# A change to a kernel

A Trainium2 kernel in raw Bass. Each change is traced through the code before it is run; then its result is given, and at the end why.

## The inputs

The reference program's inputs, by name, type and shape:

~~~text
x: float32 [4096, 128]
adj: float32 [4096, 4096]
L0_gnn_h0: float32 [4096, 128]
L0_gnn_a: float32 [256, 1]
L0_gnn_temp: float32 [5]
L1_gnn_weight: float32 [128, 128]
L1_gnn_bias: float32 [128]
L2_gnn_gcn_w: float32 [128, 128]
L2_gnn_gcn_b: float32 [128]
L2_gnn_ln_g: float32 [128]
L2_gnn_ln_b: float32 [128]
L2_gnn_w_in: float32 [128, 512]
L2_gnn_conv_w: float32 [256, 4]
L2_gnn_conv_b: float32 [256]
L2_gnn_w_xp: float32 [256, 40]
L2_gnn_w_dt: float32 [8, 256]
L2_gnn_b_dt: float32 [256]
L2_gnn_A_log: float32 [256, 16]
L2_gnn_D_skip: float32 [256]
L2_gnn_w_out: float32 [256, 128]
L3_gnn_W: float32 [128, 128]
L3_gnn_B: float32 [128]
~~~

## The kernel

This version passes the check below. Parts that the changes do not touch are left out, as marked.

~~~python
from contextlib import ExitStack
import concourse.bass as bass
from concourse import mybir
ALU = mybir.AluOpType
ACT = mybir.ActivationFunctionType
AX_X = mybir.AxisListType.X
F32, BF16, F16 = mybir.dt.float32, mybir.dt.bfloat16, mybir.dt.float16
F8, U8, I32 = mybir.dt.float8e4, mybir.dt.uint8, mybir.dt.int32
RMAX = bass.bass_isa.ReduceOp.max
P = 128
N = 4096
D = 128
NT = N // P
BANK = 512
COLS = D + 3
# ... lines 16 to 28 left out
NCH = N // T
TB = T // BANK
# ... lines 31 to 56 left out
def build(nc, A, out):
    ctx = ExitStack()
    with ctx:
# ... lines 60 to 64 left out
        y1 = sb("y1", [P, NT, 2 * COLS], F16)
        y2 = sb("y2", [P, NT, 2 * COLS], F16)
        y1b = sb("y1b", [P, NT, 2 * D], F16)
        y2b = sb("y2b", [P, NT, 2 * D], F16)
        f2row = sb("f2row", [P, N + 4], F32)
        adjt = sb("adjt", [P, 2, N], F32)
        s1r = sb("s1r", [P, 2, N], BF16)
        s1T = sb("s1T", [P, 2, N], F8)
        s2T = sb("s2T", [P, 2, N], F8)
        mT = sb("mT", [P, 2, N], F8)
        idf = sb("idf", [P, P], F32)
        idb = sb("idb", [P, P], BF16)
        ones = sb("ones", [P, P], F32)
        acol = sb("acol", [P, 2], F32)
# ... lines 79 to 95 left out
        f12 = sb("f12", [P, NT, 2], F32)
# ... lines 97 to 99 left out
        Ea2 = sb("Ea2", [P, NT], F32)
        Eb2 = sb("Eb2", [P, NT], F32)
        EE = sb("EE", [P, 2, NT], F32)
        EE2 = sb("EE2", [P, 2, NT], F32)
        Es = sb("Es", [P, 2, NT], F32)
        Es2 = sb("Es2", [P, 2, NT], F32)
        cnt = sb("cnt", [P, 3, NT], F32)
        deg = sb("deg", [P, NT], F32)
        dinv = sb("dinv", [P, NT], F32)
        dsc = sb("dsc", [P, NT], F32)
        rden = sb("rden", [P, NT], F32)
        rsum = sb("rsum", [P, NT], F32)
        k2 = sb("k2", [P, NT], F32)
        g1 = sb("g1", [P, NT], F32)
        g2 = sb("g2", [P, NT], F32)
        sc = sb("sc", [P, 48], F32)
        stat = sb("stat", [P, 4], F32)
        red = sb("red", [P, 4], F32)
        room = sb("room", [P, 4 * COLS + 2 * D + 2 * P], F32)
        ta = room[:, 0:4 * COLS].rearrange("p (k n) -> p k n", k=2)
        xn = room[:, 4 * COLS:4 * COLS + 2 * D].rearrange("p (k d) -> p k d", k=2)
        xTt = room[:, 4 * COLS + 2 * D:].rearrange("p (k d) -> p k d", k=2)
        tails = sb("tails", [P, 4 * COLS], F32)
        tb2 = tails[:, :].rearrange("p (k n) -> p k n", k=2)
        tb = tails[:, 0:2 * COLS]
        h0t = tails[:, 2 * COLS:2 * COLS + 2 * D].rearrange("p (k d) -> p k d", k=2)
        tc = sb("tc", [P, 8], F32)
        tp = sb("tp", [P, 2, 8], F32)
        bn6 = sb("bn6", [P, 6], F32)
        mv = sb("mv", [P, 2], F32)
        bn8 = sb("bn8", [P, TPC, 6], F32)
        mv8 = sb("mv8", [P, TPC, 2], F32)
        rstd8 = sb("rstd8", [P, TPC], F32)
        nb8 = sb("nb8", [P, TPC], F32)
        rstd = sb("rstd", [P, 2], F32)
        state = sb("state", [P, NH * DS], F32)
        flag = sb("flag", [P, 1], I32)
        W3, b3row = ones, a2rep
        outt = xn
        tops = adjt[:, :, :].rearrange("p a n -> p (a n)").bitcast(BF16).rearrange("p (a n w) -> p a n w", a=2, w=2)[:, :, :, 1]
        s1w, s2w, mw = (m[:, :, :].rearrange("p a n -> p (a n)").bitcast(I32).rearrange("p (a n) -> p a n", a=2) for m in (s1T, s2T, mT))
        over = [s1r[:, :, :].rearrange("p a n -> p (a n)").bitcast(F8).rearrange("p (b i) -> p b i", i=BANK),
                f2row[:, 0:N].bitcast(F8).rearrange("p (b i) -> p b i", i=BANK)]
# ... lines 143 to 149 stand in the diff
        HEAD = NT - 4
        BURSTS = {6: 3, 10: 3, 13: 2, 16: 2}
        ONES = NT - sum(BURSTS.values())
        loads = lambda st: 16 * (NT // NM) if st == "d" else 0
        def burst(k):
            ns = list(BURSTS.values())
            return ONES + sum(ns[:k]), ns[k]
        def several_at(k):
            lo, hi = CHECK["d"]
            n = burst(k)[1]
            return adjt[:, k % 2, 0:n * (hi - lo)].rearrange("p (t n) -> p t n", t=n)
        cwrow = s1r[:, 0, 0:2 * DI * KC].bitcast(F32)
        PS = ctx.enter_context(nc.psum_tensor("PS", [P, 8, BANK], F32))
        stS = nc.dram_tensor("scratch_s1T", [NT, P, N], U8).ap()
        stM = nc.dram_tensor("scratch_mT", [NT, P, N], U8).ap()
        f1d = nc.dram_tensor("scratch_f1", [1, N], F32).ap()
        f2d = nc.dram_tensor("scratch_f2", [1, N], F32).ap()
        bcd = nc.dram_tensor("scratch_bc", [2 * DS, N], F32).ap()
        h2T = f2row
        xT = feat[:, :, :].rearrange("p t d -> p (t d)")
        adj_rows = A["adj"].rearrange("(t p) n -> t p n", p=P)
        h0_rows = A["L0_gnn_h0"].rearrange("(t p) d -> t p d", p=P)
        out_rows = out.rearrange("(t p) d -> t p d", p=P)
        out_tiles = out.rearrange("(t p) d -> p t d", p=P)
        S = {n: sem(n) for n in (
            "pad", "s_f2d", "s_f1d", "f1_0", "f1_1", "s_flag", "s_x0", "s_x1", "s_x2", "s_x3", "s_a", "s_w1", "s_w", "s_id", "s_tr0", "s_xT", "s_f", "s_fc", "s_red", "s_ex", "s_exd", "s_y0", "s_y0a", "s_init",
            "v_chain", "t_chain", "a_chain", "g_chain", "p_w",
            "adj0", "adj1", "a_c", "a_s1", "a_adjT", "a_adjE", "a_s2", "a_prod", "a_ta", "a_tail", "a_feat", "a_low", "a_spl", "a_stS0", "a_stS1", "a_stM0", "a_stM1",
            "b_ldS0", "b_ldS1", "b_ldM0", "b_ldM1", "b_h0", "b_h1", "b_s2", "z_chk", "chk_adj0", "chk_adj1", "b_prod", "z_ta", "z_var", "z_std", "b_x1", "b_xTp", "b_xTe", "b_y", "b_hi", "b_tail", "b_low", "b_cp", "b_q", "b_own", "b_hs",
            "cd_ldM0", "cd_ldM1", "cd_ldM2", "cd_ldM3", "c_tail", "c_prod", "c_x", "c_xTp", "c_xTe", "c_y", "c_hi", "c_low", "c_cp",
            "d_tail", "d_more", "d_prod", "d_x", "d_xTp", "d_xTe",
            "m_x", "m_u", "m_z", "m_sz", "m_dbc", "m_dbcE", "m_dt", "m_sp", "m_dtu", "m_dtE", "m_dts", "m_dtc", "m_lp", "m_bcS", "m_B0", "m_B1", "m_B2", "m_B3", "m_C0", "m_C1", "m_C2", "m_C3", "m_r",
            "m_dA", "m_dBu", "m_h", "m_st", "m_hC", "m_y", "m_yg", "m_yo", "m_o", "m_var", "m_std", "m_x3", "m_out", "m_s0",
            "e_hC", "e_y", "e_yg", "e_yo", "e_var", "e_std", "e_r", "e_x3")}
        S.update({"g_" + n: sem("g_" + n) for n in ("bar", "in", "adj", "ask", "did", "rows", "tr", "trE", "prod", "end",
                                                    "hx", "hT", "hE", "px", "pT", "pE", "py", "fin", "std", "out")})
        before = lambda st: NT * "bcd".index(st)
        def passed(eng):
            eng.sem_inc(S["pad"], 1)
        def rows(ap):
            return ap.rearrange("p a n -> p (a n)").bitcast(F32)[:, 0:4 * T].rearrange("p (k t) -> p k t", t=T)
        u4, dt4 = rows(y1b[:, :, :]), rows(y2b[:, :, :])
        dtu4 = feat[:, :, :].rearrange("p t d -> p (t d)").rearrange("p (k t) -> p k t", t=T)
        sz4 = y1[:, :, :].rearrange("p t d -> p (t d)")[:, 0:8 * T].bitcast(F32).rearrange("p (k t) -> p k t", t=T)
# ... lines 194 to 201 left out
        hh = y2[:, :, :].rearrange("p t d -> p (t d)")[:, 0:8 * T].bitcast(F32).rearrange("p (k t) -> p k t", t=T)
# ... lines 203 to 228 left out
        cols = [slice(b * BANK, (b + 1) * BANK) for b in range(TB)]
# ... lines 230 to 253 left out
        def skips(v):
            for h in range(NH):
                v.tensor_scalar(skip[:, h, :], idf[:], dskip[:, h:h + 1], None, ALU.mult).then_inc(S["m_s0"], 1)
# ... lines 257 to 300 left out
        def mamba_pe(p, c0, part=None):
# ... lines 302 to 306 left out
            def ahead(k, c, a):
                u_, b = halves(u4, a), k % TB
                if k < 16:
# ... lines 310 to 315 left out
                    ins = p.matmul(PS[:, front(h) + b, :], wtap[:, tap, h * P:(h + 1) * P], h2T[:, bass.ds(a * T + (b * BANK + tap), BANK)], start=(tap == 0), stop=(tap == KC - 1))
                    if k % 8 == 7:
                        ins.then_inc(S["m_x"], 1)
                elif k < 20:
# ... lines 320 to 324 left out
                    ins = p.matmul(PS[:, front(h) + b, :], win[:, DI + h * P:DI + (h + 1) * P], h2T[:, bass.ds(a * T + (b * BANK + KC - 1), BANK)], start=True, stop=True)
                    if b == TB - 1:
                        ins.then_inc(S["m_z"], 1)
                elif k < 22:
                    if b == 0:
                        p.wait_ge(S["m_sz"], c * NH + NH)
                    for h in range(NH):
                        ins = p.matmul(PS[0:DTR + 2 * DS, front(0) + b, :], wxp[:, h, :], half(u4, a, h)[:, b * BANK:(b + 1) * BANK], start=(h == 0), stop=(h == NH - 1))
                    if b == TB - 1:
                        ins.then_inc(S["m_dbc"], 1)
                elif k >= 24:
# ... lines 336 to 344 left out
                    for n, term in enumerate(terms):
                        ins = p.matmul(PS[:, FRONT + b, :], idf[:], term[:, b * BANK:(b + 1) * BANK], start=(n == 0), stop=(n == 3))
                    if b == TB - 1:
                        ins.then_inc(S["m_dts"], 1)
                else:
# ... lines 350 to 354 left out
                    for b in range(TB):
                        ins = p.matmul(PS[:, front(h) + b, :], wdt[:, h * P:(h + 1) * P], dbcs[0:DTR, b * BANK:(b + 1) * BANK], start=True, stop=True)
                    ins.then_inc(S["m_dt"], 1)
            def steps(c, a, lo, hi, more, hooks={}):
                for i in range(lo, hi):
# ... lines 360 to 363 left out
                    if n == 0:
                        p.wait_ge(S["m_yg"], c * NH + (CR["m_yg"] + h))
                        passed(p)
                        for b in range(TB):
                            p.matmul(PS[:, sums_at(h) + b, :], skip[:, h, :], half(u4, a, h)[:, b * BANK:(b + 1) * BANK], start=True, stop=False)
                    last = not more and i == PER - 1
                    if last:
                        p.wait_ge(S["e_hC"], 2 if c0 else 1)
                        p.matmul(PS[:, sums_at(h), :], idf[:], hC[i % NHC][:, cols[0]], start=False, stop=True).then_inc(S["e_y"], 1)
                    p.wait_ge(S["m_hC"], c * PER + (CR["m_hC"] + i + 1))
                    for b in range(1 if last else 0, TB):
                        ins = p.matmul(PS[:, sums_at(h) + b, :], idf[:], hC[i % NHC][:, b * BANK:(b + 1) * BANK], start=False, stop=(n == DS - 1))
# ... lines 376 to 403 left out
        def mamba_scalar(s, ch, c0, part=None):
            front = [bank2(FRONT if part is None else FRONT - TB + TB * h) for h in range(NH)]
            def ahead(k, c, a):
# ... lines 407 to 418 left out
                elif k == 4:
# ... lines 420 to 422 left out
                    s.activation(dbcs, front[0][0:DTR + 2 * DS, :], ACT.Copy).then_inc(S["m_dbcE"], 1)
# ... lines 424 to 434 left out
                elif k >= 13:
# ... lines 436 to 438 left out
                    s.activation(half(dt4, a, h), front[h], ACT.Copy).then_inc(S["m_dtc"], 1)
# ... lines 440 to 666 left out
        def general_sync(q):
            q.dma_start(xs[:, :, :], A["x"].rearrange("(t p) d -> p t d", p=P)).then_inc(S["g_in"], 16)
            q.dma_start(f2row[:, 0:N], f2d[0].partition_broadcast(P)).then_inc(S["g_in"], 16)
# ... lines 670 to 687 left out
        def general_pe(p):
            def product(m):
                with p.Fori(0, NT) as it:
                    p.wait_ge(S["g_rows"], it + (1 + m * NT))
                    for g in range(8):
                        if g >= 2:
                            p.wait_ge(S["g_trE"], it * 8 + (8 * m * NT + g - 1))
                        for k in range(4):
                            j = 4 * g + k
                            src = A0 if m in (CONV, GCN) else A1
                            ins = p.transpose(PS[:, 4 + g % 2, k * P:(k + 1) * P], src[:, j * P:(j + 1) * P], idf[:])
# ... lines 699 to 703 left out
                    if m == GCN:
                        p.wait_ge(S["g_hx"], it + 1)
                        p.transpose(PS[:, 6, 0:P], xn[:, 0, :], idf[:]).then_inc(S["g_hT"], 1)
            def project(k, W):
                with p.Fori(0, NT) as t:
                    p.wait_ge(S["g_px"], t + (1 + k * NT))
                    p.transpose(PS[:, 4, 0:P], xn[:, 0, :], idf[:]).then_inc(S["g_pT"], 1)
# ... lines 711 to 722 left out
        def general_scalar(s, ch):
            def product(m):
                with s.Fori(0, NT) as it:
# ... lines 726 to 740 left out
                    for g in range(8):
                        s.wait_ge(S["g_tr"], it * 8 + (8 * m * NT + g + 1))
                        s.activation(GT[:, g * BANK:(g + 1) * BANK], PS[:, 4 + g % 2, :], ACT.Copy).then_inc(S["g_trE"], 1)
# ... lines 744 to 749 left out
            def project(k):
                with s.Fori(0, NT) as t:
                    s.wait_ge(S["g_pT"], t + (1 + k * NT))
                    s.activation(xTt[:, 0, :], PS[:, 4, 0:P], ACT.Copy).then_inc(S["g_pE"], 1)
# ... lines 754 to 766 left out
        def general_vector(v, ct, norm):
            row = lambda ap, t: ap[:, bass.ds(t, 1), :].rearrange("p o d -> p (o d)")
            z = tb[:, 0:D]
            def product(m):
                asks = [0]
                with v.Fori(0, NT) as it:
# ... lines 773 to 781 left out
                    if m in (KEYS1, KEYS2):
# ... lines 783 to 786 left out
                        ct(v.tensor_scalar(A1, f2row[:, 0:N], f12[:, bass.ds(it, 1), 0], None, ALU.add))
# ... lines 788 to 899 left out
                first = min(stop, -(-start // per) * per)
                full = first + (stop - first) // per * per
                for it in range(start, first):
                    step(it, it % per, it)
                if full > first:
                    with eng.Fori(0, (full - first) // per) as i:
                        for k in range(per):
                            step(i * per + (first + k), k, None)
                for it in range(full, stop):
                    step(it, it % per, it)
                if stop in at:
                    at[stop]()
                start = stop
            if ended is not None:
                ended()
            for it in range(n, n + lag):
                step(it, it % per, it)
        @block.sync
        def _(q):
            x_rows = A["x"].rearrange("(t p) d -> p t d", p=P)
            q.dma_start(xTt[0:2, 0, :], A["L0_gnn_a"].rearrange("(k d) o -> k (d o)", k=2)).then_inc(S["s_a"], 16)
            for k in range(4):
                q.dma_start(xs[:, 8 * k:8 * k + 8, :], x_rows[:, 8 * k:8 * k + 8, :]).then_inc(S[f"s_x{k}"], 16)
            q.dma_start(W1[:], A["L1_gnn_weight"]).then_inc(S["s_w1"], 16)
            q.dma_start(Wg[:], A["L2_gnn_gcn_w"]).then_inc(S["s_w1"], 16)
            q.dma_start(adjt[:, 0, :], adj_rows[0]).then_inc(S["adj0"], 16)
            q.dma_start(cwrow, A["L2_gnn_conv_w"].rearrange("e k -> (e k)").partition_broadcast(P)).then_inc(S["s_w"], 16)
            q.dma_start(win[:], A["L2_gnn_w_in"]).then_inc(S["s_w"], 16)
            n_w = 0
            for dst, src in (
                (coe[:], A["L0_gnn_temp"].partition_broadcast(P)),
                (b1row[:], A["L1_gnn_bias"].partition_broadcast(P)),
                (bgrow[:], A["L2_gnn_gcn_b"].partition_broadcast(P)),
                (lng[:], A["L2_gnn_ln_g"].rearrange("(p o) -> p o", o=1)),
                (lnb[:], A["L2_gnn_ln_b"].rearrange("(p o) -> p o", o=1)),
                (convb[:], A["L2_gnn_conv_b"].rearrange("(h p) -> p h", p=P)),
                (wxp[:], A["L2_gnn_w_xp"].rearrange("(h p) n -> p h n", p=P)),
                (wdt[:], A["L2_gnn_w_dt"]),
                (bdt[:], A["L2_gnn_b_dt"].rearrange("(h p) -> p h", p=P)),
                (Aneg[:], A["L2_gnn_A_log"].rearrange("(h p) n -> p h n", p=P)),
                (dskip[:], A["L2_gnn_D_skip"].rearrange("(h p) -> p h", p=P)),
                (wout[:], A["L2_gnn_w_out"].rearrange("(h p) n -> p h n", p=P)),
            ):
# ... lines 943 to 951 stand in the diff
            for it in range(NT):
                par = it % 2
                if it + 2 < NT:
                    q.wait_ge(S["a_adjT"], 4 * (it + 1))
                    q.dma_start(adjt[:, par, :], adj_rows[it + 2]).then_inc(S[f"adj{par}"], 16)
                if it % 4 == 0 and it // 4 + 2 < NG:
                    q.wait_ge(S["a_c"], it + 4)
                    group(it // 4 + 2)
                q.wait_ge(S["a_adjE"], 4 * (it + 1))
                q.dma_start(stM[it], mT[:, par, :].bitcast(U8)).then_inc(S[f"a_stM{par}"], 16)
                q.wait_ge(S["a_s1"], it + 1)
                q.dma_start(stS[it], s1T[:, par, :].bitcast(U8)).then_inc(S[f"a_stS{par}"], 16)
            for par in range(2):
                q.wait_ge(S[f"a_stS{par}"], 16 * NT // 2)
                q.wait_ge(S[f"a_stM{par}"], 16 * NT // 2)
            def entries(st, it, par, static):
                if static is None or static >= 2:
                    q.wait_ge(S["z_chk"], it + (before(st) - 1))
                elif st == "b":
                    q.wait_ge(S["a_adjT"], 4 * NT)
                else:
                    q.wait_ge(S["z_chk"], before(st) - 1 + static)
                passed(q)
                lo, hi = CHECK[st]
                q.dma_start(adjt[:, par, PLACE[st]:PLACE[st] + hi - lo], adj_rows[bass.ds(it, 1), :, lo:hi].rearrange("o p n -> (o p) n")).then_inc(S[f"chk_adj{par}"], 16)
            def several(k):
                first, n = burst(k)
                if k == 0:
                    q.wait_ge(S["z_chk"], before("d"))
                elif k >= 2:
                    q.wait_ge(S["d_more"], k - 1)
                passed(q)
                lo, hi = CHECK["d"]
                q.dma_start(several_at(k), adj_rows[first:first + n, :, lo:hi].rearrange("t p n -> p t n")).then_inc(S[f"adj{k % 2}"], 16)
            def step(it, par, static):
                entries("b", it, par, static)
                if static is None or static >= 2:
                    q.wait_ge(S["b_prod"], it - 1)
                else:
                    q.wait_ge(S["a_prod"], NT - 1 + static)
                    q.wait_ge(S["a_s2"], NT - 1 + static)
                passed(q)
                q.dma_start(s1T[:, par, :].bitcast(U8), stS[bass.ds(it, 1)].rearrange("o p n -> (o p) n")).then_inc(S[f"b_ldS{par}"], 16)
                q.dma_start(mT[:, par, :].bitcast(U8), stM[bass.ds(it, 1)].rearrange("o p n -> (o p) n")).then_inc(S[f"b_ldM{par}"], 16)
                if static == 0:
                    q.wait_ge(S["a_feat"], NT)
                if static is None or static >= 2:
                    q.wait_ge(S["b_q"], it - 1)
                passed(q)
                q.dma_start(h0t[:, par, :], h0_rows[bass.ds(it, 1)].rearrange("o p d -> (o p) d")).then_inc(S[f"b_h{par}"], 16)
            tiles(q, step)
            for st, prev in (("c", "b"), ("d", "c")):
                def step(it, par, static):
                    if static is None or static < NT:
                        if static is None or static >= NM:
                            q.wait_ge(S[st + "_prod"], it - (NM - 1))
                        elif st == "d":
                            q.wait_ge(S["c_prod"], NT - (NM - 1) + static)
                        elif static < 2:
                            q.wait_ge(S["b_s2"], NT - 1 + static)
                        else:
                            q.wait_ge(S["b_prod"], NT - 3 + static)
                        passed(q)
                        q.dma_start(masks4[par].bitcast(U8), stM[bass.ds(it, 1)].rearrange("o p n -> (o p) n")).then_inc(S[f"cd_ldM{par}"], 16)
                    if (static is None or static >= 2) and singly[0]:
                        entries(st, it - 2, par % 2, None if static is None else static - 2)
                singly = [True]
                def ended():
                    singly[0] = False
                if st == "d":
                    hooks = between(SYNC_D, lambda k: mamba_sync(q, 0, k))
                    hooks.update({it: (lambda k: lambda: several(k))(k) for k, it in enumerate(SYNC_BURSTS)})
                    hooks[ONES + 2] = ended
                    tiles(q, step, lag=2, per=NM, at=hooks)
                else:
                    tiles(q, step, lag=2, per=NM)
            mamba_sync(q, 0)
            q.wait_ge(S["m_out"], CR["m_out"] + 16 * (NCH + 1))
            q.wait_ge(S["s_f2d"], 16)
            if_general(q, general_sync)
        @block.tensor
        def _(p):
            p.wait_ge(S["s_id"], 4)
            p.wait_ge(S["s_a"], 16)
            p.transpose(PS[:, 3, BANK - 2:BANK], xTt[0:2, 0, :], idf[0:2, 0:2]).then_inc(S["s_a"], 1)
            def scores(b):
# ... lines 1038 to 1046 stand in the diff
                if g >= 3:
                    p.wait_ge(S["s_xT"], g - 2)
                for k in range(4):
                    ins = p.transpose(PS[:, g % 3, k * P:(k + 1) * P], xs[:, 4 * g + k, :], idf[:])
                ins.then_inc(S["s_tr0"], 1)
                if g >= 1:
                    scores(g - 1)
            scores(7)
# ... lines 1055 to 1068 stand in the diff
                if new:
                    p.wait_ge(S[f"adj{par}"], 16 * (it // 2 + 1) if static is not None else 16 * (it - par) // 2 + 16)
                def turned(g):
                    if not new:
                        return
                    if static != 0:
                        p.wait_ge(S["a_adjE"], 4 * it + (g - 3))
                    bank = PS[:, 4 + g, :].bitcast(BF16)
                    for k in range(8):
                        j = 8 * g + k
                        ins = p.transpose(bank[:, k * P:(k + 1) * P], tops[:, par, j * P:(j + 1) * P], idb[:])
                    ins.then_inc(S["a_adjT"], 1)
                turned(0)
                turned(1)
                for g in range(4):
                    if old:
                        if static == 1:
                            p.wait_ge(S["s_y0"], 8 * g + 8)
                        if g == 0:
                            p.wait_ge(S["a_s1"], it)
                            if static is None or static >= 3:
                                p.wait_ge(S["a_tail"], it - 2)
                            passed(p)
                        for j in range(8 * g, 8 * g + 8):
                            p.matmul(PS[:, 2 * op, 0:2 * COLS], s1T[:, op, j * P:(j + 1) * P], y1[:, j, :], start=(j == 0), stop=(j == NT - 1))
                    if g < 2:
                        turned(g + 2)
                if old:
                    p.wait_ge(S["a_s2"], it)
                    passed(p)
                    for j in range(NT):
                        if static == 1 and j % 8 == 0:
                            p.wait_ge(S["s_y0"], NT + j + 8)
                        ins = p.matmul(PS[:, 2 * op + 1, 0:2 * COLS], s2T[:, op, j * P:(j + 1) * P], y2[:, j, :], start=(j == 0), stop=(j == NT - 1))
                    ins.then_inc(S["a_prod"], 1)
            tiles(p, step, lag=1)
            def step(it, par, static):
                if static is None or 2 <= static < NT + 2:
                    turn("b", it - 2, par, it - 2)
                if static is None or static < NT:
                    p.wait_ge(S[f"b_ldS{par}"], (it - par) * 8 + 16)
                    if static is None or static >= 2:
                        p.wait_ge(S["b_tail"], it - 1)
# ... lines 1112 to 1135 left out
            def turn(st, t, par, before):
# ... lines 1137 to 1140 left out
                p.transpose(PS[:, bank, 0:P], xn[:, par, :], idf[:]).then_inc(S[st + "_xTp"], 1)
# ... lines 1142 to 1147 left out
            tiles(p, step, lag=3, ended=opening("c", "b", y1))
            for st, W, y, prev in (("c", Wg, y1, "b"), ("d", None, y2, "c")):
# ... lines 1150 to 1167 left out
                else:
                    tiles(p, step, lag=2, per=NM, ended=opening("d", "c", y2))
            p.wait_ge(S["d_xTe"], NT)
            p.wait_ge(S["s_red"], 3)
            p.matmul(PS[:, FRONT, 0:4], ones[:], red[:], start=True, stop=True).then_inc(S["s_red"], 1)
            mamba_pe(p, 0)
            if_general(p, general_pe)
        @block.gpsimd
        def _(g):
            g.memset(idf[:], 0.0).then_inc(S["s_id"], 1)
            g.memset(idb[:], 0.0).then_inc(S["s_id"], 1)
            g.wait_ge(S["s_id"], 2)
            for m in (idf, idb):
                g.affine_select(out=m[:], in_=m[:], compare_op=ALU.not_equal, fill=1.0, base=0, pattern=[[-1, P]], channel_multiplier=1).then_inc(S["s_id"], 1)
            g.wait_ge(S["s_red"], 1)
            g.partition_all_reduce(stat[:], red[:], P, RMAX).then_inc(S["s_red"], 1)
            def own(k):
                r = slice(k * NT // 4, (k + 1) * NT // 4)
                g.tensor_tensor(feat[:, r, :], feat[:, r, :], k2[:, r].unsqueeze(2).broadcast_to([P, NT // 4, D]), ALU.mult).then_inc(S["b_own"], 1)
                g.wait_ge(S["b_own"], 2 * k + 1)
                g.tensor_tensor(xs[:, r, :], xs[:, r, :], feat[:, r, :], ALU.add).then_inc(S["b_own"], 1)
            g.wait_ge(S["s_ex"], 3)
            g.wait_ge(S["a_feat"], NT)
            own(0)
            def step(it, par, static):
                tile = lambda ap, t: ap[:, bass.ds(t, 1), :].rearrange("p o d -> p (o d)")
                if static is None or static < NT:
                    g.wait_ge(S[f"b_h{par}"], (it - par) * 8 + 16)
                    passed(g)
                    g.tensor_scalar(h0t[:, par, :], h0t[:, par, :], sc[:, 26:27], None, ALU.mult).then_inc(S["b_hs"], 1)
                    g.wait_ge(S["b_own"], 2 if static is not None and static < 4 else 8)
                    g.wait_ge(S["b_hs"], it + 1)
                    passed(g)
                    g.tensor_tensor(tile(xs, it), tile(xs, it), h0t[:, par, :], ALU.add).then_inc(S["b_q"], 1)
                if static in (1, 2, 3):
                    own(static)
                if static is None or static >= 2:
                    g.wait_ge(S["b_x1"], it - 1)
                    passed(g)
                    g.tensor_tensor(tile(xs, it - 2), xn[:, par, :], b1row[:], ALU.add).then_inc(S["b_cp"], 1)
            tiles(g, step, lag=2)
            def step(it, par, static):
                g.wait_ge(S["c_x"], it + 1)
                g.tensor_copy(xs[:, bass.ds(it, 1), :].rearrange("p o d -> p (o d)"), xn[:, par, :]).then_inc(S["c_cp"], 1)
            tiles(g, step)
            mamba_gpsimd(g, 0)
            if_general(g, general_gpsimd)
        @block.scalar
        def _(s):
# ... lines 1217 to 1232 stand in the diff
            s.wait_ge(S["s_w"], 16 * 14)
            ch.begin()
# ... lines 1235 to 1240 stand in the diff
            s.activation(Ea[:], Ea2[:], ACT.Exp)
            ch(s.activation(Eb[:], Eb2[:], ACT.Exp))
            s.sem_inc(S["s_exd"], 1)
            ch(s.activation(sc[:, 8:10], sc[:, 6:8], ACT.Sqrt))
            s.sem_inc(S["s_exd"], 1)
            ch.end(); ch.close()
            def high():
                s.wait_ge(S["s_y0a"], 1)
                for k, y in ((0, y1), (1, y2)):
                    for t in range(NT):
                        s.activation(y[:, t, 0:D], xs[:, t, :], ACT.Copy, scale=Es[:, k, t:t + 1]).then_inc(S["s_init"], 1)
            def step(it, par, static):
                t = it - 2
                if static == 1:
                    high()
                if static is None or 2 <= static < NT + 2:
                    s.wait_ge(S["a_prod"], it - 1)
                    if static is None or static >= 4:
                        s.wait_ge(S["a_tail"], it - 3)
                    s.activation(ta[:, par, :], PS[:, 2 * par, 0:2 * COLS], ACT.Copy, scale=Ea[:, bass.ds(t, 1)]).then_inc(S["a_ta"], 1)
                if static is None or static < NT:
                    for g in range(4):
                        s.wait_ge(S["a_adjT"], 4 * it + g + 1)
                        if g == 0 and (static is None or static >= 2):
                            s.wait_ge(S[f"a_stM{par}"], (it - par) * 8)
                            s.wait_ge(S["a_s2"], it - 1)
                        passed(s)
                        s.activation(mT[:, par, g * 1024:(g + 1) * 1024], PS[:, 4 + g, :].bitcast(BF16), ACT.Copy, saturate=False).then_inc(S["a_adjE"], 1)
                if par == 0 and (static is None or static >= 4):
                    s.wait_ge(S["a_feat"], it - 2)
                    for k in (4, 3):
                        f = feat[:, bass.ds(it - k, 1), :].rearrange("p o d -> p (o d)")
                        s.activation(y1b[:, bass.ds(it - k, 1), 0:D].rearrange("p o d -> p (o d)"), f, ACT.Copy, scale=Es2[:, 0, bass.ds(it - k, 1)])
                        s.activation(y2b[:, bass.ds(it - k, 1), 0:D].rearrange("p o d -> p (o d)"), f, ACT.Copy, scale=Es2[:, 1, bass.ds(it - k, 1)]).then_inc(S["a_spl"], 1)
            tiles(s, step, lag=3)
            s.wait_ge(S["s_ex"], 2)
            s.activation(dsc[:], dinv[:], ACT.Sqrt).then_inc(S["s_exd"], 1)
            s.wait_ge(S["s_ex"], 3)
            def rstd_step(st, t, par):
                s.wait_ge(S["z_var"], t + (before(st) + 1))
                s.activation(rstd[:, par:par + 1], mv[:, 1:2], ACT.Sqrt, bias=sc[:, 12:13]).then_inc(S["z_std"], 1)
            def evac_xT(st, t, par):
                s.wait_ge(S[st + "_xTp"], t + 1)
                s.activation(xTt[:, par, :], PS[:, 4, 0:P], ACT.Copy).then_inc(S[st + "_xTe"], 1)
            def step(it, par, static):
                if static is None or 2 <= static < NT + 2:
                    evac_xT("b", it - 2, par)
                if static is None or static >= 3:
                    t = it - 3
                    s.wait_ge(S["b_y"], t + 1)
                    s.activation(y1[:, bass.ds(t, 1), 0:D].rearrange("p o d -> p (o d)"), PS[:, 6 - par, 0:D], ACT.Copy, scale=dsc[:, bass.ds(t, 1)]).then_inc(S["b_hi"], 1)
                if static is None or static < NT:
# ... lines 1293 to 1295 left out
                    s.activation(ta[:, par, 0:2 * D], PS[:, 2 * par, 0:2 * D], ACT.Copy, scale=g1[:, bass.ds(it, 1)]).then_inc(S["z_ta"], 1)
                    rstd_step("b", it, par)
            tiles(s, step, lag=3)
            def step(it, par, static):
# ... lines 1300 to 1302 left out
                if static is None or static < NT:
                    s.wait_ge(S["c_prod"], it + 1)
                    if static is None or static >= 2:
                        s.wait_ge(S["c_tail"], it - 1)
                    s.activation(ta[:, par, 0:D], PS[:, par, D:2 * D], ACT.Copy, scale=deg[:, bass.ds(it, 1)]).then_inc(S["z_ta"], 1)
                if static is None or static >= 2:
                    s.wait_ge(S["c_y"], t + 1)
                    s.activation(y2[:, bass.ds(t, 1), 0:D].rearrange("p o d -> p (o d)"), PS[:, 5 + par, 0:D], ACT.Copy, scale=sc[:, 11:12]).then_inc(S["c_hi"], 1)
                if static is None or static < NT:
                    rstd_step("c", it, par)
            tiles(s, step, lag=2)
            def step(it, par, static):
                if static is None or static >= 2:
                    t = it - 2
                    s.wait_ge(S["d_xTp"], t + 1)
                    s.activation(h2T[:, bass.ds(t * P + 3, P)], PS[:, 2 + par, 0:P], ACT.Identity, scale=lng[:, 0:1], bias=lnb[:, 0:1]).then_inc(S["d_xTe"], 1)
                if static is None or static < NT:
                    s.wait_ge(S["d_prod"], it + 1)
                    if static is None or static >= 2:
                        s.wait_ge(S["d_tail"], it - 1)
                    s.activation(ta[:, par, 0:D], PS[:, par, D:2 * D], ACT.Copy, scale=sc[:, 13:14]).then_inc(S["z_ta"], 1)
                    rstd_step("d", it, par)
            tiles(s, step, lag=2, at=between(ACT_D, lambda k: mamba_scalar(s, ch, 0, k)))
            mamba_scalar(s, ch, 0)
            if_general(s, lambda q: general_scalar(q, ch))
        @block.vector
        def _(v):
            ch = Chain(v, S["v_chain"])
            def compare(g, part):
                for b in range(8 * part, 8 * part + 8):
                    ins = v.tensor_scalar(over[g][:, b, :], f1g[:, g, :], nf2[:, b:b + 1], None, ALU.is_gt, saturate=False)
                ins.then_inc(S["a_c"], 1)
            ch.begin()
            ch(v.memset(ones[:], 1.0))
            v.wait_ge(S["s_a"], 18)
            v.tensor_scalar(a2rep[:], ones[:], acol[:, 0:1], None, ALU.mult).then_inc(S["s_a"], 1)
            for k in range(4):
                v.wait_ge(S[f"s_x{k}"], 16)
                r = xs[:, 8 * k:8 * k + 8, :].rearrange("p t d -> p (t d)")
                ch.mark(v.tensor_reduce(tc[:, k:k + 1], r, AX_X, ALU.max))
                ch.mark(v.tensor_reduce(tc[:, 4 + k:5 + k], r, AX_X, ALU.min))
            ch.need(ch.k)
            ch.mark(v.tensor_reduce(red[:, 2:3], tc[:, 0:4], AX_X, ALU.max))
            ch(v.tensor_reduce(red[:, 3:4], tc[:, 4:8], AX_X, ALU.min))
            ch(v.tensor_scalar(red[:, 3:4], red[:, 3:4], -1.0, None, ALU.mult))
            ch(v.tensor_tensor(red[:, 2:3], red[:, 2:3], red[:, 3:4], ALU.max))
# ... lines 1349 to 1361 stand in the diff
            ch(v.tensor_scalar(sc[:, 1:2], stat[:, 0:1], -ALPHA, None, ALU.mult))
            ch(v.tensor_tensor(sc[:, 14:15], stat[:, 0:1], stat[:, 1:2], ALU.add))
            ch(v.tensor_scalar(sc[:, 2:3], stat[:, 2:3], 1e-30, 1.0 / HALFMAX, ALU.max, ALU.mult))
            ch(v.reciprocal(sc[:, 3:4], sc[:, 2:3]))
            ch(v.tensor_scalar(sc[:, 4:5], sc[:, 2:3], SUMSCALE, None, ALU.mult))
            ch(v.tensor_scalar(sc[:, 5:6], sc[:, 2:3], SUMSCALE * 2.0, None, ALU.mult))
            ch(v.tensor_scalar(Ea[:], f12[:, :, 0], stat[:, 0:1], None, ALU.add))
            ch(v.tensor_scalar(Ea2[:], Ea[:], 1.0 - ALPHA, 0.0, ALU.mult, ALU.min))
            ch(v.tensor_scalar(Eb2[:], Ea[:], ALPHA - 1.0, 0.0, ALU.mult, ALU.min))
            ch(v.memset(sc[:, 28:29], EPS * EPS))
            v.memset(sc[:, 12:13], EPS).then_inc(S["s_ex"], 1)
            v.wait_ge(S["s_w"], 16 * 14)
            ch(v.tensor_tensor(wtap[:, :, :], cwrow.rearrange("p (e k) -> p k e", k=KC),
                               win[:, 0:DI].unsqueeze(1).broadcast_to([P, KC, DI]), ALU.mult))
            v.wait_ge(S["f1_0"], 16)
            compare(0, 0)
            v.wait_ge(S["s_exd"], 1)
            ch(v.tensor_scalar(Es[:], EE[:], sc[:, 3:4], None, ALU.mult))
            v.tensor_scalar(Es2[:], EE[:], sc[:, 3:4], 0.5, ALU.mult, ALU.mult).then_inc(S["s_y0a"], 1)
            ch(v.tensor_tensor(Ea2[:], Ea[:], Ea[:], ALU.mult))
            ch(v.tensor_tensor(Eb2[:], Eb[:], Eb[:], ALU.mult))
            ch(v.tensor_tensor(EE2[:], EE[:], EE[:], ALU.mult))
            for part in range(1, 4):
                compare(0, part)
            v.wait_ge(S["s_exd"], 2)
            ch(v.tensor_scalar(sc[:, 8:10], sc[:, 8:10], 1e-30, ROWNORM / HALFMAX, ALU.max, ALU.mult))
            ch(v.reciprocal(sc[:, 10:12], sc[:, 8:10]))
            ch(v.tensor_copy(sc[:, 13:14], sc[:, 9:10]))
            ch(v.tensor_scalar(sc[:, 20:25], coe[:, 0:5], -1.0, 1.0, ALU.mult, ALU.add))
            ch(v.tensor_tensor(sc[:, 25:26], sc[:, 21:22], coe[:, 0:1], ALU.mult))
            ch(v.tensor_tensor(sc[:, 26:27], sc[:, 21:22], sc[:, 20:21], ALU.mult))
            ch(v.tensor_scalar(sc[:, 27:28], coe[:, 3:4], -1.0, None, ALU.mult))
            for y, k in ((y1, 0), (y2, 1)):
# ... lines 1395 to 1402 stand in the diff
                    v.wait_ge(S["s_init"], k * NT + t + 1)
                    v.scalar_tensor_tensor(out=y[:, t, COLS:COLS + D], in0=xs[:, t, :], scalar=Es[:, k, t:t + 1], in1=y[:, t, 0:D], op0=ALU.mult, op1=ALU.subtract).then_inc(S["s_y0"], 1)
            ct = Chain(v, S["g_chain"])
            tt = Chain(v, S["t_chain"])
            def row(ap, t):
                return ap[:, bass.ds(t, 1), :].rearrange("p o d -> p (o d)")
            def step(it, k, static):
                par, q = it % 2 if static is not None else k % 2, k % 4
                g = k // 4
                if par == 1 and (static is None or static >= 5):
                    for o in (5, 4):
                        low(it - o)
                def over_next():
                    if q == 0:
                        v.wait_ge(S[f"f1_{1 - g}"], 2 * (it - k) + 16 * (g + 1))
                        if static == 0:
                            v.wait_ge(S["s_f2d"], 16)
                        else:
                            v.wait_ge(S["a_s1"], it)
                        passed(v)
                    compare(1 - g, q)
                if static is None or 0 < static < NT - 4:
                    over_next()
                if static is None or 2 <= static < NT + 2:
                    sums(it, par, static, it - 2)
                if static is None or static < NT:
                    v.wait_ge(S["a_adjE"], 4 * (it + 1))
                    v.wait_ge(S["a_c"], it - q + 4)
                    if static is None or static >= 2:
                        v.wait_ge(S[f"a_stS{par}"], (it - par) * 8)
                        v.wait_ge(S["a_prod"], it - 1)
                    v.tensor_tensor(blocks(s1w, par), blocks(mw, par), overw[g][:, :, q * 32:(q + 1) * 32], ALU.bitwise_and).then_inc(S["a_s1"], 1)
                    if static == 0:
                        firstlow(0, y1)
                    v.wait_ge(S["a_s1"], it + 1)
                    v.tensor_tensor(s2w[:, par, :], mw[:, par, :], s1w[:, par, :], ALU.bitwise_xor).then_inc(S["a_s2"], 1)
                    if static == 0:
                        firstlow(1, y2)
                        over_next()
                if par == 1 and (static is None or 3 <= static < NT + 2):
                    pair(it - 3)
            def blocks(w, par):
                return w[:, par, :].rearrange("p (b w) -> p b w", w=32)
            def sums(it, par, static, t):
                one = lambda ap: ap[:, bass.ds(t, 1)]
                tt.begin(t, 4)
                Bq = PS[:, 2 * par + 1, 0:2 * COLS]
                sq = slice(D + 1, D + 2 + COLS, COLS)
# ... lines 1451 to 1463 left out
            def pair(t):
# ... lines 1465 to 1467 left out
                lo, hi = tb2[:, :, 0:D], tb2[:, :, COLS:COLS + D]
                s4 = tp[:, :, 5]
                ct.mark(v.tensor_tensor(s4, tp[:, :, 2], tp[:, :, 3], ALU.add))
                ct(v.tensor_tensor(tb2[:, :, 0:D + 1], tb2[:, :, 0:D + 1], tb2[:, :, COLS:COLS + D + 1], ALU.add))
# ... lines 1472 to 1525 left out
            def check(st, it, par):
                v.wait_ge(S[f"chk_adj{par}"], (it - par) * 8 + (16 + 16 * (NT // 2) * "bcd".index(st)))
                lo, hi = CHECK[st]
# ... lines 1529 to 1539 left out
            def stepB(it, par, static):
                def split(t, par):
                    lowpart("b", y1, dsc[:, bass.ds(t, 1)], t, par)
# ... lines 1543 to 1577 left out
            def stepC(it, par, static):
                def split():
                    lowpart("c", y2, sc[:, 11:12], it - 2, par)
# ... lines 1581 to 1639 left out
            v.tensor_reduce(red[:, 0:1], cnt[:, :, :].rearrange("p k t -> p (k t)"), AX_X, ALU.add).then_inc(S["s_red"], 1)
            v.wait_ge(S["s_red"], 4)
# ... lines 1642 to 1666 left out
~~~

## The check

Each version is built for the chip and then run in the instruction-level simulator with its race detector on. The run must end, and the outputs must be finite and agree with the reference within bounds. A version can fail by a data race, a semaphore race, a deadlock, NaN or inf, wrong values, a read of memory that it has not written, or a refusal by the build. The simulator fills memory that was never written with NaN and refuses most reads of bytes that still belong to an earlier tile. The race detector takes semaphore waits and drains, with what follows from them, as order. Queue order serves between TensorE's matmuls and transposes, except in the row-tile case below; on another engine it does not order a compute instruction's write after an earlier compute instruction's read, whatever the distance. It also counts as data races, when nothing orders them, two engines on one PSUM bank and 32-partition quadrant, reads included; two matmuls from different row tiles of one tiling mode into one bank and quadrant; and two Pool instructions in which different Q7 cores both read or both write the same 16 partitions, the cores being counted from each operand's start partition. A wait on an engine's compute instruction covers its earlier compute instructions. Most reads of SBUF or PSUM bytes last written under another tensor's name are refused, padding included.

## Change 1, to the kernel above

~~~diff
--- before.py
+++ after.py
@@ -143,7 +143,7 @@
         overw = [o.rearrange("p b i -> p (b i)").bitcast(I32).rearrange("p (b w) -> p b w", w=P) for o in over]
         f1g = y2b[:, NT - 8:NT, :].rearrange("p t d -> p (t d)").bitcast(F32).rearrange("p (g i) -> p g i", i=BANK)
         NG = NT // 4
-        CHECK = {"b": (0, N // 2), "c": (N // 2, 3 * N // 4), "d": (3 * N // 4, N)}
+        CHECK = {"b": (0, 9 * N // 16), "c": (9 * N // 16, 7 * N // 8), "d": (7 * N // 8, N)}
         PLACE = {"b": 0, "c": 0, "d": 3 * N // 4}
         masks4 = [m[:, k, :] for m in (mT, s1T) for k in range(2)]
         NM = len(masks4)
@@ -943,9 +943,9 @@
                 q.dma_start(dst, src).then_inc(S["s_w"], 16)
                 n_w += 1
             q.dma_start(adjt[:, 1, :], adj_rows[1]).then_inc(S["adj1"], 16)
-            q.wait_ge(S["s_fc"], 8)
-            q.dma_start(f1d, f2row[0:1, 0:N]).then_inc(S["s_f1d"], 16)
-            q.dma_start(f2d, f2row[1:2, 0:N]).then_inc(S["s_f2d"], 16)
+            q.wait_ge(S["s_fc"], 1)
+            q.dma_start(f1d.rearrange("o (t p) -> (o t) p", p=P), f2row[0:NT, 0:P]).then_inc(S["s_f1d"], 16)
+            q.dma_start(f2d.rearrange("o (t p) -> (o t) p", p=P), f2row[0:NT, P:2 * P]).then_inc(S["s_f2d"], 16)
             def group(g):
                 q.dma_start(f1g[:, g % 2, :], f1d[0, g * BANK:(g + 1) * BANK].partition_broadcast(P)).then_inc(S[f"f1_{g % 2}"], 16)
             q.wait_ge(S["s_f1d"], 16)
@@ -1038,9 +1038,9 @@
                 p.wait_ge(S["s_xT"], b + 1)
                 if b == 0:
                     p.wait_ge(S["s_a"], 18)
-                if b >= 4:
-                    p.wait_ge(S["s_fc"], b - 3)
-                p.matmul(PS[0:2, 4 + b % 4, :], acol[:], xT[:, b * BANK:(b + 1) * BANK], start=True, stop=True).then_inc(S["s_f"], 1)
+                for t in range(4 * b, 4 * b + 4):
+                    ins = p.matmul(PS[:, 4, 2 * t:2 * t + 2], xT[:, t * P:(t + 1) * P], acol[:], start=True, stop=True)
+                ins.then_inc(S["s_f"], 1)
             for g in range(8):
                 if g % 2 == 0:
                     p.wait_ge(S[f"s_x{g // 2}"], 16)
@@ -1055,14 +1055,12 @@
             p.wait_ge(S["s_a"], 19)
             for g in range(2):
                 p.matmul(PS[:, 1 + g, :], a2rep[:], xT[:, g * BANK:(g + 1) * BANK], start=True, stop=True).then_inc(S["s_tr0"], 1)
-            for b in range(8):
-                p.wait_ge(S["s_fc"], b + 1)
-                for k in range(4):
-                    t = 4 * b + k
-                    ins = p.transpose(PS[:, 0, 2 * t:2 * t + 2], f2row[0:2, t * P:(t + 1) * P], idf[0:2, 0:2])
-            ins.then_inc(S["s_f"], 1)
             p.wait_ge(S["p_w"], 1)
             p.matmul(PS[:, 3, 0:2 * D], ones[:], tb[:, 0:2 * D], start=True, stop=True).then_inc(S["s_f"], 1)
+            p.wait_ge(S["s_red"], 1)
+            for k in range(2):
+                ins = p.transpose(PS[0:NT, 0, k * P:(k + 1) * P], f12[:, :, k], idf[:])
+            ins.then_inc(S["s_f"], 1)
             def step(it, par, static):
                 new, old = static is None or static < NT, static is None or static >= 1
                 op = 1 - par
@@ -1217,16 +1215,9 @@
             ch = Chain(s, S["a_chain"])
             s.wait_ge(S["s_a"], 17)
             s.activation(acol[:], PS[:, 3, BANK - 2:BANK], ACT.Copy).then_inc(S["s_a"], 1)
-            def scores(b):
-                s.wait_ge(S["s_f"], b + 1)
-                s.activation(f2row[0:2, b * BANK:(b + 1) * BANK], PS[0:2, 4 + b % 4, :], ACT.Copy).then_inc(S["s_fc"], 1)
             for g in range(8):
                 s.wait_ge(S["s_tr0"], g + 1)
                 s.activation(xT[:, g * BANK:(g + 1) * BANK], PS[:, g % 3, :], ACT.Copy).then_inc(S["s_xT"], 1)
-                if g >= 2:
-                    scores(g - 2)
-            scores(6)
-            scores(7)
             for g in range(2):
                 s.wait_ge(S["s_tr0"], 9 + g)
                 s.activation(f1g[:, g, :], PS[:, 1 + g, :], ACT.Copy).then_inc(S[f"f1_{g}"], 16)
@@ -1235,6 +1226,8 @@
             ch(s.activation(coe[:], coe[:], ACT.Sigmoid))
             ch(s.activation(Aneg[:], Aneg[:], ACT.Exp))
             ch(s.activation(Aneg[:], Aneg[:], ACT.Copy, scale=-1.0))
+            s.wait_ge(S["s_f"], 10)
+            s.activation(f2row[0:NT, 0:2 * P], PS[0:NT, 0, 0:2 * P], ACT.Copy).then_inc(S["s_fc"], 1)
             s.wait_ge(S["s_ex"], 1)
             s.activation(EE[:, 0, :], f12[:, :, 1], ACT.Exp, bias=sc[:, 0:1])
             s.activation(EE[:, 1, :], f12[:, :, 1], ACT.Exp, bias=sc[:, 1:2], scale=ALPHA)
@@ -1349,13 +1342,16 @@
             v.wait_ge(S["s_w1"], 32)
             ch(v.tensor_tensor(tb[:, 0:D], W1[:], W1[:], ALU.mult))
             v.tensor_tensor(tb[:, D:2 * D], Wg[:], Wg[:], ALU.mult).then_inc(S["p_w"], 1)
-            v.wait_ge(S["s_f"], 9)
-            ch(v.tensor_copy(f12[:, :, :].rearrange("p t k -> p (t k)"), PS[:, 0, 0:2 * NT]))
+            for y in (y1, y2):
+                ch(v.memset(y[:, :, D + 2], 1.0))
+                ch(v.memset(y[:, :, COLS + D + 2], 0.0))
+            v.wait_ge(S["s_f"], 8)
+            ch(v.tensor_copy(f12[:, :, :].rearrange("p t k -> p (t k)"), PS[:, 4, 0:2 * NT]))
             ch(v.tensor_reduce(red[:, 0:1], f12[:, :, 1], AX_X, ALU.max))
             ch(v.tensor_reduce(red[:, 1:2], f12[:, :, 1], AX_X, ALU.min))
             v.tensor_scalar(red[:, 1:2], red[:, 1:2], -1.0, None, ALU.mult).then_inc(S["s_red"], 1)
             ch(v.tensor_scalar(nf2[:], f12[:, :, 1], -1.0, None, ALU.mult))
-            v.wait_ge(S["s_f"], 10)
+            v.wait_ge(S["s_f"], 9)
             ch(v.tensor_reduce(sc[:, 6:8], PS[:, 3, 0:2 * D].rearrange("p (k d) -> p k d", k=2), AX_X, ALU.max))
             v.wait_ge(S["s_red"], 2)
             ch(v.tensor_scalar(sc[:, 0:1], stat[:, 0:1], -1.0, None, ALU.mult))
@@ -1395,8 +1391,6 @@
                 for c, E in ((D, EE), (D + 1, EE2)):
                     ch(v.tensor_scalar(y[:, :, c], E[:, k, :], SUMSCALE, None, ALU.mult))
                     ch(v.scalar_tensor_tensor(out=y[:, :, COLS + c], in0=E[:, k, :], scalar=SUMSCALE, in1=y[:, :, c], op0=ALU.mult, op1=ALU.subtract))
-                ch(v.memset(y[:, :, D + 2], 1.0))
-                ch(v.memset(y[:, :, COLS + D + 2], 0.0))
             ch.end(); ch.close()
             def firstlow(k, y):
                 for t in range(NT):
~~~

### Trace

Step 1. The diff, hunk by hunk.
- CHECK: b becomes columns 0 to 2304, c 2304 to 3584, d 3584 to 4096. It touches `adjt`; PLACE stays.
- Sync: the wait is `s_fc` 1, and the f1d and f2d stores read `f2row[0:32, 0:128]` and `[0:32, 128:256]`.
- PE `scores`: four [128,2] outputs per b in bank 4, one `s_f` each b, and the `s_fc` wait goes.
- PE tail: the 32 small transposes into bank 0 go. The weight-norm matmul makes `s_f` 9. A wait for `s_red` 1 and two transposes into `PS[0:32, 0, 0:256]` make `s_f` 10.
- Scalar: `scores` goes. One copy of bank 0 to `f2row[0:32, 0:256]` comes after `s_f` 10, with `s_fc` 1.
- Vector: four memsets of `y1`/`y2` columns move up, f12 comes from bank 4 after `s_f` 8, and the norm reduce waits for 9. The last hunk removes the old memsets.

Step 2. Column ranges. The widths 2304, 1280 and 512 add to 4096 with shared edges, so every column is checked once. Pass b lands at `adjt[:, par, 0:2304]` and c at 0:1280. Single d tiles land at 3072:3584. Bursts of 3 or 2 tiles cover 0:1536 or 0:1024 of a half, still below PLACE 3072. The burst view has shape [P, 3, 512] at most, and `several` takes lo and hi from the same table. Does the first b load hit a live row? It waits for `a_adjT` 4*NT = 128, after every phase-a transpose of `adjt`. Loads from it = 2 wait for `z_chk`. The body of `check` is left out beyond `lo, hi = CHECK[st]`, so its scratch cannot be judged. No printed line places another buffer in `adjt` columns 1024:1280 or 2048:2304 during c or b.

Step 3. Score values. `matmul(PS[:, 4, 2*t:2*t+2], xT[:, t*P:(t+1)*P], acol[:])` contracts over 128 features: output partition p, column 2t+k, is score k of node 128t+p. For b = 0, t = 0..3 fills columns 0..7; b = 3 fills 24..31; b = 7 fills 56..63. The vector copy reads 0:64 into f12 as `(t k)`, the layout the old transposes gave. Does each `start=True` damage neighbours? The Trainium skill states that it clears has_written bits over the bank and not data, and each of these groups is a single matmul, so nothing accumulates afterwards. Operands are fp32 in SBUF, output fp32 in one bank.

Step 4. Inputs of scores. `p.wait_ge(S["s_xT"], b + 1)` covers `xT` block b. `s_a` 18 is 16 from the DMA, 1 from the PE transpose and 1 from the scalar write of `acol`. Both waits remain.

Step 5. Semaphore `s_f`. Increments all come from PE: 8 scores, the norm matmul as 9, the f12 transposes as 10. The skill says matmuls complete in program order, so vector's 8 means all scores and 9 means bank 3 is ready; scalar's 10 means bank 0 is ready. No second engine increments it in the printed lines.

Step 6. Bank 4. The old bank-reuse wait went along with the readers on scalar. Now PE writes it in b = 0..7 while nobody reads, and vector reads after 8. The next write is `turned(0)` of step 0, which has no `a_adjE` wait at static 0. Could it overlap the f12 copy? PE first passes `p.wait_ge(S["s_red"], 1)`, incremented by the vector negate issued after the copy. A wait covers that engine's earlier instructions, and the copy is also in the chain, so this is ordered. Banks 5, 6 and 7 no longer have score users at all.

Step 7. Bank 0. Its earlier reader is scalar's xT copy for g = 6; PE's `scores(7)` waited for `s_xT` 8. The f12 transposes come after. The next writer is the phase-a product at static 1, op = 0, `PS[:, 0, 0:2*COLS]`. Is scalar's f2row copy finished? That product waits for `s_y0` 8; vector raises it in `firstlow` after `s_init`, which scalar's `high()` raises after the f2row copy in its own queue. That chain closes it. Banks 1 and 2, being read into f1g meanwhile, are different banks.

Step 8. The f12 transposes. Input `f12[:, :, k]` is [128, 32] with element step 2, identity [128,128], output [32,128], starting at partition 0. Row t, column p holds f12[p, t, k]. f12 was written before `s_red` 1. Scalar copies both halves as 32 x 256 fp32. `f1d.rearrange("o (t p) -> (o t) p")` puts row t at 128t: k = 0 goes to f1d and k = 1 to f2d, as rows 0 and 1 did.

Step 9. f2row lifetime. Scalar writes it, `s_fc` 1 lets sync read it, and vector's first `compare(1, 0)` overwrites columns 0:1024 on all partitions after `s_f2d` 16. Is the f1d store's read also finished by then? Vector has no direct wait on `s_f1d`. Both stores have an outer dimension of 32, so each uses 16 engines. The skill says that when a later descriptor on one queue of an engine completes, an earlier one has finished reading; both stores come from SP with the same split. A full `s_f2d` therefore covers f1d's reads on each engine. The broadcast loads of f1d wait for `s_f1d` itself. Nothing printed reads the columns of f2row that scalar no longer fills; over[1] is fully rewritten by four compares before use.

Step 10. Can the new waits close a cycle? Vector: `p_w`, memsets, `s_f` 8, `s_red` 1, then `s_f` 9, `s_red` 2. PE: `p_w`, `s_f` 9, `s_red` 1, then `s_f` 10. Scalar: f1g, `s_w` 224 (14 loads, all issued by sync before its `s_fc` wait), `s_f` 10, `s_fc`, then `s_ex` 1. Vector reaches `s_ex` 1 using GpSimd's `s_red` 2, which needs only `s_red` 1. No arrow returns. `s_red` 1 can only be met first by vector, since GpSimd's increment follows its wait for 1.

Step 11. Memsets. Columns D+2 = 130 and COLS+D+2 = 261 are disjoint from `high()` (0:128), `firstlow` (131:259) and the sum columns 128, 129, 259, 260. Four chain calls move, total unchanged. PE's first read follows `s_y0`, raised later by the same engine. No printed early user shares y1 or y2; `sz4` and `hh` are Mamba buffers.

Step 12. Weighing. No fault follows from the printed lines. The riskiest new access is PE's reuse of bank 4 straight after vector's f12 read, closed by `p.wait_ge(S["s_red"], 1)`. What remains open is the hidden body of `check` at width 2304, and any left-out wait on `s_f` or `s_fc`. The forecast is that the version should pass.

Verdict before the run: it passes the check (chance of passing: 83 in 100).

### Result

The version passed the check. It also gave the right result on a Trainium2 chip.

## Why change 1 passed

A near version failed with a data race:

~~~text
PsumBankConflict: PSUM bank conflict (core 0): Activation READ(PS) and the earlier PE WRITE(PS) both use PSUM bank 5, partitions 0-31, and nothing orders them: the earlier instruction is PE instruction #86 and engine Activation is only synchronized with PE instructions through #70.
Prior Instruction I-2166 :  PE Matmult out=[dt.bfloat16@PS_set+6016:[[8192, 128], [1, 128]]] in=[dt.bfloat16@idb_set:[[128, 128], [1, 128]], dt.bfloat16@adjt_set+3841:[[16384, 128], [2, 128]]] start_tensor_calc=True stop_tensor_calc=True is_transpose=True tile_size=(128, 128) tile_position=(0, 0)  update:S[a_adjT]++1
[cut]
~~~

From that version to this one:

~~~diff
--- before.py
+++ after.py
@@ -1060,5 +1060,5 @@
             p.wait_ge(S["s_red"], 1)
             for k in range(2):
-                ins = p.transpose(PS[0:NT, 5, k * P:(k + 1) * P], f12[:, :, k], idf[:])
+                ins = p.transpose(PS[0:NT, 0, k * P:(k + 1) * P], f12[:, :, k], idf[:])
             ins.then_inc(S["s_f"], 1)
             def step(it, par, static):
@@ -1228,5 +1228,5 @@
             ch(s.activation(Aneg[:], Aneg[:], ACT.Copy, scale=-1.0))
             s.wait_ge(S["s_f"], 10)
-            s.activation(f2row[0:NT, 0:2 * P], PS[0:NT, 5, 0:2 * P], ACT.Copy).then_inc(S["s_fc"], 1)
+            s.activation(f2row[0:NT, 0:2 * P], PS[0:NT, 0, 0:2 * P], ACT.Copy).then_inc(S["s_fc"], 1)
             s.wait_ge(S["s_ex"], 1)
             s.activation(EE[:, 0, :], f12[:, :, 1], ACT.Exp, bias=sc[:, 0:1])
~~~

The easiest place to break is the PSUM bank that carries the `f12` transposes while ScalarE copies it to `f2row`. Right after `ins.then_inc(S["s_f"], 1)`, PE enters phase a. At static 0, `turned(0)` and `turned(1)` write banks 4 and 5 with no `a_adjE` wait.

The near version put the transposes in bank 5. Its message names the write: PE instruction #86, I-2166, at bf16 offset 6016 = 5*1024 + 7*128. That is bank 5, k = 7 of `turned(1)`, carrying `a_adjT`. ScalarE was synchronized with PE only through #70, likely the last `f12` transpose, met by `s.wait_ge(S["s_f"], 10)`. The read is likely the `f2row` copy, since the message does not name that instruction.

In this version the pair uses bank 0. The next printed write there is the first product at static 1, behind `p.wait_ge(S["s_y0"], 8 * g + 8)`. VectorE raises `s_y0` after `s_init`, which ScalarE raises in `high()`, behind the copy in its queue.

Bank 4 holds the scores. `p.wait_ge(S["s_red"], 1)` keeps `turned(0)` behind VectorE's `f12` copy.

The deciding rule, in the message and the Trainium skill's PSUM page, is that two engines on one bank and quadrant need an order, whatever the addresses.

The trace in hindsight. The forecast was right. Step 7 decided it: it asked whether the `f2row` copy is finished before bank 0 is written again and closed this with `s_y0`, `s_init` and the scalar queue. Step 6 closed the bank 4 twin with `s_red`. Step 6 also saw that static 0 has no `a_adjE` wait, the gap that broke the near version in bank 5.



Steps 2 and 12 left open the hidden body of `check` and any left-out waits on `s_f` or `s_fc`. The pass settles these for the simulator, and the chip run gave the right result. Step 12 ranked bank 4 as the riskiest access. The near version's failure was on the other short-lived read, the transposes copied by ScalarE, which step 7 covers.

To carry over. When a setup result is moved to another PSUM bank, find the next writer of that bank on the PE queue, including the first trip of the following loop where its reuse wait is skipped. Then name the wait that places this write after the reader.
